# A change to a kernel

A Trainium2 kernel in raw Bass. Each change is traced through the code before it is run; then its result is given, and at the end why.

## The inputs

The reference program's inputs, by name, type and shape:

~~~text
L0_attn_x: float32 [32, 256, 128]
L0_attn_Wq: float32 [128, 128]
L0_attn_Wk: float32 [128, 128]
L0_attn_Wv: float32 [128, 128]
L0_attn_gate_w: float32 [128, 128]
L0_attn_gate_b: float32 [128]
L0_attn_p_w: float32 [128, 128]
L0_attn_p_b: float32 [128]
L0_attn_out_w: float32 [128, 128]
L0_attn_out_b: float32 [128]
L0_attn_clock_w: float32 [128, 16]
L0_attn_clock_b: float32 [16]
L0_attn_ln1_g: float32 [128]
L0_attn_ln1_b: float32 [128]
L0_attn_ln2_g: float32 [128]
L0_attn_ln2_b: float32 [128]
L0_attn_mlp_w1: float32 [128, 512]
L0_attn_mlp_b1: float32 [512]
L0_attn_mlp_w2: float32 [512, 128]
L0_attn_mlp_b2: float32 [128]
L0_ffn_centroids: float32 [8, 128]
L0_ffn_ln_g: float32 [8, 128]
L0_ffn_ln_b: float32 [8, 128]
L0_ffn_w1: float32 [8, 128, 512]
L0_ffn_b1: float32 [8, 512]
L0_ffn_w2: float32 [8, 512, 128]
L0_ffn_b2: float32 [8, 128]
L1_attn_W_in: float32 [128, 256]
L1_attn_conv_w: float32 [256, 1, 4]
L1_attn_conv_b: float32 [256]
L1_attn_W_x: float32 [256, 40]
L1_attn_W_dt: float32 [8, 256]
L1_attn_b_dt: float32 [256]
L1_attn_A_log: float32 [256, 16]
L1_attn_D: float32 [256]
L1_attn_W_out: float32 [256, 128]
L1_ffn_cn_w1: float32 [128, 128]
L1_ffn_cn_b1: float32 [128]
L1_ffn_cn_w2: float32 [128, 64]
L1_ffn_cn_b2: float32 [64]
L1_ffn_cn_w3: float32 [64, 32]
L1_ffn_cn_b3: float32 [32]
L1_ffn_cn_w4: float32 [32, 1]
L1_ffn_cn_b4: float32 [1]
L1_ffn_gc_w1: float32 [128, 64]
L1_ffn_gc_b1: float32 [64]
L1_ffn_gc_w2: float32 [64, 32]
L1_ffn_gc_b2: float32 [32]
L1_ffn_gc_w3: float32 [32, 1]
L1_ffn_gc_b3: float32 [1]
L1_ffn_adaptive_range: float32 [1]
~~~

## The kernel

This version passes the check below. Parts that the changes do not touch are left out, as marked.

~~~python
from contextlib import ExitStack, contextmanager
from itertools import count
import numpy as np
import concourse.bass as bass
from concourse import mybir
fp32 = mybir.dt.float32
bf16 = mybir.dt.bfloat16
i32 = mybir.dt.int32
ALU = mybir.AluOpType
ACT = mybir.ActivationFunctionType
AX = mybir.AxisListType
P = 128
SEQS, T, D = 32, 256, 128
# ... lines 14 to 17 left out
TS = STEP // P
H, DH = 16, 8
HS = 4
# ... lines 21 to 28 left out
DHV = DI // P
CYCLES = 3
EPS = 1e-5
LN2 = float(np.log(2.0))
QK_SHIFT = 20
EXP_LN = "natural_log_exp_and_others"
READ = 9 + 1 + 2
BIG = 1e30
EXPERT_SEMS = """loaded0 loaded1 loaded2 loaded3 loaded4 loaded5 sent0 sent1 sent2
            xn x_t xt_sb xl weights hidden relu_sb result passed w_passed
            o o_st mv mv2 ln rs nm on y2 y2_st xno"""
SCAN_SEMS = """
# ... lines 41 to 44 left out
ROT_SEMS = """
            sign st_in st_out mv_in mv_out ln rs total gc gc_sb base passed
            load0_0 load0_1 load0_2 load0_3 load1_0 load1_1 load1_2 load1_3 xl0 xl1 xl2 xl3 tin0 tin1 tin2 tin3 got0 got1 got2 got3
# ... lines 48 to 57 left out
def program(nc, dram, out):
    ctx = ExitStack()
    with ctx:
        def scratch(name, rows, cols):
            return nc.dram_tensor(name, [rows, cols], fp32, kind="Internal").ap()
# ... lines 63 to 70 left out
        def keep(name, shape, dtype=fp32):
            return ctx.enter_context(nc.sbuf_tensor(name, shape, dtype))
        c = dict(
            vec=keep("vec", [P, dram["vec"].shape[1]]),
            rows=keep("rows", [P, 2, P]),
            cent=keep("cent", [P, E]),
            w_c=keep("w_c", [P, dram["w_c"].shape[1]]),
            w_dt=keep("w_dt", [DR, DI]),
            w_conv=keep("w_conv", [P, TAPS, DI]),
            neg_a_r=keep("neg_a_r", [P, DHV, NS]),
            y_sel=keep("y_sel", [P, 4, 32]),
            w_bc=keep("w_bc", [P, 2, DHV, P]),
            consts=keep("consts", [P, dram["consts"].shape[1]]),
            ident_b=keep("ident_b", [P, P], bf16),
            mask_b=keep("mask_b", [P, 2, P], bf16),
            skip_diag=keep("skip_diag", [P, DHV, P]),
            b1_split=keep("b1_split", [P, P], bf16),
            b2_split=keep("b2_split", [P, D], bf16),
            strict_b=keep("strict_b", [P, P], bf16),
            ones_b=keep("ones_b", [P, P], bf16),
            row_no=keep("row_no", [P, 1]),
            fill=keep("fill", [P, E]),
            tile_col=keep("tile_col", [1, 3, ETILES], i32),
            pad_row=keep("pad_row", [1, E], i32),
        )
        layer0 = ctx.enter_context(ExitStack())
        for name, shape in (("w_a", [P, dram["w_a"].shape[1]]), ("w_1", [P, E * F]), ("w_2", [P, E * F])):
# ... lines 98 to 112 left out
        for name, width in W_C:
            c[name] = c["w_c"][:, at:at + width]
# ... lines 115 to 121 stand in the diff
        layer0.close()
        last_store = scan_layer(nc, d, c, psum, block, sems[1], lambda eng: experts_over(eng, sems[0]))
        rotation(nc, d, c, banks, out, block, sems[2], sems[1], last_store)
def split3(dve, chain, src, dst, hi, rest, mid, rows):
    chain(dve.tensor_copy(hi, src))
    chain(dve.tensor_tensor(rest, src, hi, ALU.subtract))
    chain(dve.tensor_copy(mid, rest))
    chain(dve.tensor_copy(dst[0:rows], hi))
# ... lines 130 to 136 stand in the diff
            f_st f_mv f_vv f_ln f_rs f_xn f_xl f_xl2 f_xlb f_xt f_xt_sb f_gate f_clock f_pre0 f_pre1 f_abs f_exp f_log f_u1 f_log1 f_back f_lost f_soft f_sp1
            f_p f_max f_shift f_nb f_pe f_sp f_cum f_clip f_gcp f_lgcp f_px f_pcs f_lpcs
            f_q f_qs f_sq f_ra f_rb f_rq f_ssq f_mq f_lq f_zq f_zq2 f_fq f_qt
            f_k f_ks f_sk f_ka f_kb f_rk f_ssk f_mk f_lk f_zk f_fk f_k1 f_k2 f_km f_v f_vaug
            s_score s_exp s_av s_avs s_tr s_rec s_o
            m_ot m_ot_sb m_ow m_x1 m_x1b m_st m_mv m_ln m_rs m_h m_ht m_ht_sb m_up m_gelu m_dn
            m_x2 m_st2 m_mv2 m_ln2 m_rs2 m_yn m_y1 m_st3 m_mv3 m_vv3 m_ln3 m_rs3 m_xl2
            m_x2t m_x2t_sb m_aff m_aff_sb
            r_dve r_hot r_neg r_exp r_rank r_pos r_slot r_passed r_sent0 r_sent1
            t_dve t_blank t_table t_pad
            p_a_log p_consts p_small p_e_vec p_expert p_scan p_later p_blank p_bias p_turned p_b1 p_b1_out p_b1_in p_b2 p_dve p_pool p_act""")
        sb = lambda name, shape, dtype=fp32: ctx.enter_context(nc.sbuf_tensor(name, shape, dtype))
        front = sb("front", [P, 5 * STEP])
# ... lines 150 to 172 left out
        rot_b = sb("rot_b", [P, STEP])
        factor = sb("factor", [P, STEP])
# ... lines 175 to 181 stand in the diff
        x_m = sb("x_m", [P, TS, D])
        xlb_m = sb("xlb_m", [P, TS, D])
        o_t = sb("o_t", [P, STEP])
        x1 = sb("x1", [P, TS, D])
        x1b = sb("x1b", [P, TS, D])
        stats_m = sb("m_stats", [P, TS, 6])
        mv_m = sb("m_mean_var", [P, TS, 2])
        ln_m = sb("m_ln", [P, TS])
        rs_m = sb("m_rstd", [P, TS])
        vv_m = sb("m_vv", [P, 2, TS])
        h_tok = sb("h_tok", [P, TS, D])
        h_t = sb("h_t", [P, STEP])
        g = sb("g", [P, FC, STEP])
        x2 = sb("x2", [P, TS, D])
        row = [sb(f"row{n}", [P, TS, RW]) for n in range(2)]
        xl2 = sb("xl2", [P, TS, D])
        hold = sb("a_hold", [P, 1])
        aff = sb("aff", [P, TS, E])
        best = sb("best", [P, TS])
        neg = sb("neg", [P, TS])
        first = sb("first", [P, TS])
# ... lines 203 to 215 left out
        of = sb("of", [1, ETILES])
        before = sb("before", [1, ETILES])
# ... lines 218 to 228 left out
        a_rows = early(P, DHV * NS * 8).rearrange("p (f n e) -> p f n e", f=DHV, n=NS)
        conv_rows = early(P, TAPS * DI).rearrange("p (t e) -> p t e", t=TAPS)
# ... lines 231 to 236 stand in the diff
        of_tile = lambda a: a.unsqueeze(2).to_broadcast([P, TS, D])
        cos = c["cos"].unsqueeze(1).to_broadcast([P, 2, T])
        sin = c["sin"].unsqueeze(1).to_broadcast([P, 2, T])
        rows = lambda ap, at: ap[bass.ds(at, STEP), :].rearrange("(j p) d -> p j d", p=P)
        w_down = c["w_down"].rearrange("p (c d) -> p c d", c=FC)
        def since(eng, sem, count):
            if not isinstance(count, int) or count > 0:
                eng.wait_ge(sem, count)
# ... lines 245 to 247 left out
        def sp_step(sp, k, half, p, ln, front, scores, late, mid, tail):
            reg = lambda v: v if isinstance(v, int) else sp.snap(v)
            one_on, two_back, three_back, stored = (reg(v) for v in (k + 1, k - 2, k - 3, k * 16 - 16))
            two_ahead, two_behind, three_behind, here = (
                reg(v) for v in (k * STEP + 2 * STEP, k * STEP - 2 * STEP, k * STEP - 3 * STEP, k * STEP))
            if not isinstance(k, int) or 0 <= k < PAIRS - 2:
                sp.wait_ge(s["f_xn"], one_on)
                sp.wait_ge(s["f_xl"], one_on)
                sp.dma_start(x_in[p][:, :, :], rows(dram["x"], two_ahead)).then_inc(x_loaded[p], 16)
            if mid:
                since(sp, s["m_x1"], two_back)
                sp.wait_ge(s["xlb_stored"], stored)
                sp.dma_start(xlb_m[:, :, :], rows(d["xlb"], two_behind)).then_inc(s["xlb_loaded"], 16)
            if tail:
                since(sp, s["m_y1"], three_back)
                sp.dma_start(x_m[:, :, :], rows(dram["x"], three_behind)).then_inc(s["xm_loaded"], 16)
# ... lines 264 to 266 left out
        def pe_step(pe, k, half, p, ln, front, scores, late, mid, tail):
# ... lines 268 to 270 left out
            def transposes(dst, src, sem):
                for j in range(TS):
                    last = pe.transpose(dst[:, j * P:(j + 1) * P], src[:, j, :], c["ident"])
                last.then_inc(sem, 1)
            def quad(n, u, par):
                b, v = n // HS, n % HS
                since(pe, s["s_exp"], u * 8 + n)
                if n == 0:
                    pe.wait_ge(s["f_qt"], u + 1)
                    pe.wait_ge(s["f_km"], u + 1)
                for st in range(HS):
                    qq, kk = q_t[par][32 * st:32 * st + 32, b * T:b * T + T], k_m[par][32 * st:32 * st + 32, v, b * T:b * T + T]
                    pe.matmul(RING[st][:, 0:T], kk[:, 0:P], qq, start=True, stop=True, tile_position=(32 * st, 0))
                for st in range(HS):
                    qq, kk = q_t[par][32 * st:32 * st + 32, b * T:b * T + T], k_m[par][32 * st:32 * st + 32, v, b * T:b * T + T]
                    pe.matmul(RING[st][:, T:T + P], kk[:, P:T], qq[:, P:T], start=False, stop=True,
# ... lines 287 to 294 stand in the diff
                if n == 0:
                    pe.wait_ge(s["f_vaug"], u + 1)
                if n % 2 == 0:
# ... lines 298 to 308 stand in the diff
            def back(i, u):
                pe.wait_ge(s["s_avs"], u * 4 + i + 1)
                for j in range(4):
                    last = pe.transpose(AV[:, j * P:(j + 1) * P], avs[:, j * P:(j + 1) * P], c["ident"])
                last.then_inc(s["s_tr"], 1)
            def bias(first, last):
                for e in range(first, last):
                    ins = pe.matmul(AV[0:E, :], lnb_eye[:, e, :], c["w_1"][:, e * F:(e + 1) * F], start=e == 0, stop=e == E - 1)
                if last == E:
                    ins.then_inc(s["p_bias"], 1)
            def turned():
                group_of = c["ones_blk"].rearrange("p (g e) -> p g e", e=8)[:, :, 0]
                for hf in range(DHV):
                    ins = pe.matmul(RING[3][:, hf * NS:(hf + 1) * NS], a_rows[:, hf, :, :].rearrange("p n e -> p (n e)"), group_of,
# ... lines 323 to 328 left out
            if tail:
                pe.wait_ge(s["m_h"], k - 2)
# ... lines 331 to 377 left out
            if k == 1:
                pe.wait_ge(s["p_dve"], READ)
# ... lines 380 to 395 left out
            if scores:
                quad(1, k - 1, q)
# ... lines 398 to 400 left out
            if scores:
                weigh(0, k - 1, q)
            if tail:
                pe.wait_ge(s["m_xl2"], k - 2)
                if ln:
                    pe.wait_ge(s["f_xt_sb"], k + 2)
                transposes(M, xl2, s["m_x2t"])
            if scores:
                weigh(1, k - 1, q)
                quad(2, k - 1, q)
            if tail:
                pe.wait_ge(s["m_x2t_sb"], k - 2)
                for j in range(TS):
                    last = pe.matmul(M[:, j * E:(j + 1) * E], o_t[:, j * P:(j + 1) * P], c["cent"][:, :], start=True, stop=True)
                last.then_inc(s["m_aff"], 1)
            if scores:
# ... lines 417 to 428 left out
            if mid:
                pe.wait_ge(s["s_o"], 8 * k - 8)
# ... lines 431 to 435 left out
            if tail:
# ... lines 437 to 441 left out
                pe.matmul(FA[:, 0:TS * E], c["strict_b"][:, :], hot.rearrange("p j e -> p (j e)"), start=True, stop=False,
                          skip_group_check=True)
                for j in range(TS):
                    last = pe.matmul(FA[:, (j + 1) * E:(TS + 1) * E].rearrange("p (j e) -> p j e", e=E), c["ones_b"][:, :],
                                     hot[:, j:j + 1, :].to_broadcast([P, TS - j, E]), start=False, stop=j == TS - 1,
                                     skip_group_check=True)
# ... lines 448 to 456 left out
            if scores:
                weigh(3, k - 1, q)
                quad(5, k - 1, q)
# ... lines 460 to 467 left out
            if scores:
                weigh(4, k - 1, q)
# ... lines 470 to 481 stand in the diff
                act.activation(avs[:, :], AV[:, :], ACT.Copy).then_inc(s["s_avs"], 1)
# ... lines 483 to 485 left out
            if tail:
                act.wait_ge(s["m_ht"], k - 2)
                since(act, s["m_up"], 4 * k - 12)
                act.activation(h_t[:, :], M[:, :], ACT.Identity, scale=c["ln2_g"], bias=c["ln2_b"]).then_inc(s["m_ht_sb"], 1)
            if scores:
                act.wait_ge(s["f_v"], k)
                since(act, s["s_av"], 8 * k - 16)
                act.activation(v_a[q][:, :, :, 0:DH], FA.rearrange("p (j h d) -> p j h d", j=TS, h=H), ACT.Copy).then_inc(s["f_vaug"], 1)
# ... lines 494 to 509 left out
            if ln:
# ... lines 511 to 514 left out
                act.activation(rs[q][:, :, :], vv[:, :, :], ACT.Exp, scale=-0.5).then_inc(s["f_rs"], 1)
# ... lines 516 to 528 left out
            if tail:
# ... lines 530 to 532 left out
                act.activation(rs_m[:, :], ln_m[:, :], ACT.Exp, scale=-0.5).then_inc(s["m_rs2"], 1)
            if front:
                act.wait_ge(s["f_abs"], k + 1)
                act.activation(mag[:, :, :], mag[:, :, :], ACT.Exp, scale=-1.0).then_inc(s["f_exp"], 1)
# ... lines 537 to 554 left out
            if tail:
                act.wait_ge(s["m_ln3"], k - 2)
                act.activation(row[q][:, :, RS0:RS1 + 1].rearrange("p j v -> p v j"), vv_m[:, :, :], ACT.Exp, scale=-0.5).then_inc(s["m_rs3"], 1)
# ... lines 558 to 560 left out
            if ln:
                act.wait_ge(s["f_xt"], k + 2)
                since(act, s["f_v"], k)
                act.activation(xt[q][:, :], M[:, :], ACT.Identity, scale=c["ln1_g"], bias=c["ln1_b"]).then_inc(s["f_xt_sb"], 1)
            if scores:
                exps(1, k - 1)
# ... lines 567 to 570 left out
            if tail:
                act.wait_ge(s["m_x2t"], k - 2)
                act.activation(o_t[:, :], M[:, :], ACT.Copy).then_inc(s["m_x2t_sb"], 1)
            if front:
                act.wait_ge(s["f_mq"], k + 1)
                act.activation(lnorm[:, :], lnorm[:, :], ACT.Ln, scale=2.0 ** QK_SHIFT).then_inc(s["f_lq"], 1)
                act.wait_ge(s["f_clip"], k + 1)
                since(act, s["f_zk"], k)
                act.activation(lgcp[:, :], cum[:, :], ACT.Exp, scale=-1.0).then_inc(s["f_gcp"], 1)
            if scores:
                av_copy(0, k - 1)
                exps(2, k - 1)
            if front:
                act.wait_ge(s["f_gcp"], k + 1)
                act.activation(lgcp[:, :], lgcp[:, :], ACT.Ln, bias=1e-8).then_inc(s["f_lgcp"], 1)
                act.wait_ge(s["f_pcs"], k + 1)
                act.activation(pcs[:, :], pcs[:, :], ACT.Ln, bias=1e-8).then_inc(s["f_lpcs"], 1)
            if scores:
                exps(3, k - 1)
            if front:
                act.wait_ge(s["f_zq2"], k + 1)
                act.activation(factor[:, :], factor[:, :], ACT.Exp, bias=0.5 * QK_SHIFT * LN2).then_inc(s["f_fq"], 1)
# ... lines 593 to 595 left out
            if front:
                act.wait_ge(s["f_mk"], k + 1)
                act.activation(lnorm[:, :], lnorm[:, :], ACT.Ln, scale=2.0 ** QK_SHIFT).then_inc(s["f_lk"], 1)
            if scores:
                exps(4, k - 1)
            if tail:
                act.wait_ge(s["r_neg"], k - 2)
                act.activation(neg[:, :], neg[:, :], ACT.Exp).then_inc(s["r_exp"], 1)
            if front:
                act.wait_ge(s["f_zk"], k + 1)
                act.activation(factor[:, :], factor[:, :], ACT.Exp, bias=0.5 * QK_SHIFT * LN2).then_inc(s["f_fk"], 1)
            if scores:
                av_copy(1, k - 1)
                exps(5, k - 1)
            if mid:
                act.wait_ge(s["m_mv"], k - 1)
                act.activation(ln_m[:, :], mv_m[:, :, 1], ACT.Ln, bias=EPS).then_inc(s["m_ln"], 1)
                act.wait_ge(s["m_ln"], k - 1)
# ... lines 614 to 620 stand in the diff
        prepared = [0]
        def dve_step(dve, k, half, p, ln, front, scores, late, mid, tail):
            q = 1 - p
            def prep(ins):
                prepared[0] += 1
                ins.then_inc(s["p_dve"], 1)
                dve.wait_ge(s["p_dve"], prepared[0])
            def heads_rec(i, u):
                dve.wait_ge(s["s_tr"], u * 4 + i + 1)
                dve.reciprocal(rec[:, :, :], AV.rearrange("q (n s w) -> q n s w", n=4, s=HS)[:, :, :, DH]).then_inc(s["s_rec"], 1)
            def heads_o(i, u, par):
                b, vp = i // 2, i % 2
                tr = AV.rearrange("q (v r s w) -> q v r s w", v=2, r=2, s=HS)
                dve.wait_ge(s["s_rec"], u * 4 + i + 1)
                if i == 0:
                    since(dve, s["m_ot"], u - 1)
                for r in range(2):
                    o = o_tok[par][:, 2 * b + r, :].rearrange("q (s v w) -> q s v w", s=HS, v=HS)[:, :, 2 * vp:2 * vp + 2, :].rearrange("q s v w -> q v s w")
                    w = rec.rearrange("q (v r) s -> q v r s", v=2)[:, :, r, :].unsqueeze(3).to_broadcast([P, 2, HS, DH])
                    dve.tensor_tensor(o, tr[:, :, r, :, 0:DH], w, ALU.mult).then_inc(s["s_o"], 1)
# ... lines 641 to 644 left out
            def bn_aggr(to, st, sem):
                dve.memset(hold[:, :], 0.0)
                for j in range(TS):
                    last = dve.bn_aggr(to[:, j, :], st[:, j, :])
                last.then_inc(sem, 1)
            def centred(dst, src, mean_var, rstd, sem):
                for j in range(TS):
                    last = dve.tensor_scalar(dst[:, j, :], src[:, j, :], mean_var[:, j, 0:1], rstd[:, j:j + 1], ALU.subtract, ALU.mult)
                last.then_inc(sem, 1)
            if tail:
                dve.wait_ge(s["m_rs"], k - 2)
                centred(h_tok, x1, mv_m, rs_m, s["m_h"])
            if ln:
                dve.wait_ge(x_loaded[q], 16 * half + 16 * (1 + p))
                since(dve, s["f_xl"], k)
                bn_stats(stats, x_in[q], s["f_st"])
# ... lines 661 to 668 left out
            if k == 1:
                dve.wait_ge(s["p_turned"], 1)
                prep(dve.tensor_copy(c["neg_a_r"][:, :, :], RING[3][:, 0:DHV * NS].rearrange("p (f n) -> p f n", f=DHV)))
                dve.wait_ge(s["p_bias"], 1)
                dve.tensor_tensor(b_1, AV[0:E, :], b_1, ALU.add).then_inc(s["p_b1"], 1)
# ... lines 674 to 692 left out
            if tail:
                dve.wait_ge(s["m_x1b"], k - 2)
# ... lines 695 to 715 left out
            if tail:
# ... lines 717 to 720 left out
                dve.tensor_tensor(row[q][:, :, 0:D], h_tok[:, :, :], x_m[:, :, :], ALU.add).then_inc(s["m_y1"], 1)
# ... lines 722 to 725 left out
            if late:
# ... lines 727 to 730 left out
            if late:
# ... lines 732 to 736 left out
                dve.scalar_tensor_tensor(pre[:, 0, :], pre[:, 0, :], 0.0, log[:, 0, :], ALU.max, ALU.add).then_inc(s["f_sp"], 1)
            if tail:
                dve.wait_ge(s["m_rs3"], k - 2)
                dve.scalar_tensor_tensor(row[q][:, :, NM0:NM1 + 1], mv_m[:, :, 0:1].to_broadcast([P, TS, 2]), -1.0,
                                         row[q][:, :, RS0:RS1 + 1], ALU.mult, ALU.mult)
                since(dve, s["m_x2t"], k - 3)
                centred(xl2, row[q][:, :, 0:D], mv_m, row[q][:, :, RS0], s["m_xl2"])
            if front:
                dve.wait_ge(s["f_sp"], k + 1)
                since(dve, s["f_gcp"], k)
                dve.tensor_tensor_scan(cum[:, :], c["reset"], pre[:, 0, :], 0.0, ALU.mult, ALU.add).then_inc(s["f_cum"], 1)
# ... lines 748 to 771 left out
            if tail:
                dve.wait_ge(s["r_dve"], 9 * k - 26)
                dve.tensor_tensor(hot_f[:, :, :], aff[:, :, :], best[:, :].unsqueeze(2).to_broadcast([P, TS, E]), ALU.is_ge).then_inc(s["r_dve"], 1)
# ... lines 775 to 778 left out
            if tail:
                dve.wait_ge(s["r_dve"], 9 * k - 25)
                dve.tensor_tensor(hot_f[:, :, :], hot_f[:, :, :], order[:, :].unsqueeze(1).to_broadcast([P, TS, E]), ALU.mult).then_inc(s["r_dve"], 1)
# ... lines 782 to 795 left out
            if tail:
                dve.wait_ge(s["r_rank"], k - 2)
                since(dve, s["r_pos"], k - 3)
                dve.tensor_tensor(pos[:, :, :], FA[:, 0:TS * E].rearrange("p (j e) -> p j e", e=E),
                                  c["fill"][:, :].unsqueeze(1).to_broadcast([P, TS, E]), ALU.add).then_inc(s["r_dve"], 1)
            if front:
# ... lines 802 to 805 left out
                dve.wait_ge(s["f_kb"], k + 1)
# ... lines 807 to 813 stand in the diff
                dve.wait_ge(s["r_hot"], k - 2)
                dve.tensor_tensor(pos[:, :, :], pos[:, :, :], hot[:, :, :], ALU.mult).then_inc(s["r_dve"], 1)
# ... lines 816 to 825 left out
            if mid:
# ... lines 827 to 829 left out
                dve.tensor_tensor(x1[:, :, :], tok(M), xlb_m[:, :, :], ALU.add).then_inc(s["m_x1"], 1)
                dve.wait_ge(s["m_x1"], k - 1)
# ... lines 832 to 842 left out
            if scores:
# ... lines 844 to 847 left out
            if scores:
                heads_o(1, k - 1, q)
            if tail:
# ... lines 851 to 854 left out
                dve.wait_ge(s["r_slot"], k - 2)
                dve.tensor_scalar(tok_f[:, :], tok_f[:, :], float(STEP), None, ALU.add).then_inc(s["r_dve"], 1)
        def pool_step(pool, k, half, p, ln, front, scores, late, mid, tail):
            q = 1 - p
            if front:
                pool.wait_ge(s["f_rs"], k + 1)
                since(pool, s["xlb_stored"], 16 * k)
                pool.tensor_tensor(xl[:, :, :], x_in[p][:, :, :], of_tile(mv[p][:, :, 0]), ALU.subtract).then_inc(s["f_xl"], 1)
            if tail:
                if front:
                    pool.wait_ge(s["f_nb"], k + 1)
                pool.wait_ge(s["m_x1"], k - 2)
                since(pool, s["m_x2"], k - 3)
                pool.tensor_tensor(x1b[:, :, :], x1[:, :, :], c["rows"][:, 1:2, :].to_broadcast([P, TS, D]), ALU.add).then_inc(s["m_x1b"], 1)
            if front:
                pool.wait_ge(s["f_xl"], k + 1)
                pool.tensor_tensor(xl[:, :, :], xl[:, :, :], of_tile(rs[p][:, 0, :]), ALU.mult).then_inc(s["f_xl2"], 1)
                pool.wait_ge(s["f_back"], k + 1)
                pool.tensor_tensor(mag[:, 1, :], mag[:, 1, :], one_up[:, :], ALU.subtract).then_inc(s["f_lost"], 1)
                pool.wait_ge(s["f_lost"], k + 1)
                pool.tensor_tensor(log[:, 1, :], log[:, 1, :], mag[:, 1, :], ALU.add).then_inc(s["f_soft"], 1)
            if tail:
                pool.wait_ge(s["r_slot"], k - 2)
                pool.sem_inc(s["r_passed"], 1)
                for j in range(TS):
                    pool.indirect_dma_start(out=d["rows_in"], out_offset=bass.IndirectOffsetOnAxis(ap=idx[q][:, j:j + 1], axis=0),
                                            in_=row[q][:, j, :], in_offset=None).then_inc(sent[q], 16)
            if front:
                pool.wait_ge(s["f_xl2"], k + 1)
                pool.tensor_tensor(xl[:, :, :], xl[:, :, :], c["rows"][:, 0:1, :].to_broadcast([P, TS, D]), ALU.add).then_inc(s["f_xlb"], 1)
# ... lines 885 to 897 left out
        def _(sp):
            sp.dma_start(neg_a, dram["a_log"]).then_inc(s["p_a_log"], 16)
            sp.dma_start(x_in[0][:, :, :], rows(dram["x"], 0)).then_inc(x_loaded[0], 16)
            sp.dma_start(c["consts"][:, :], dram["consts"]).then_inc(s["p_consts"], 16)
            sp.dma_start(e_vec[:, :], dram["e_vec"]).then_inc(s["p_e_vec"], 16)
            sp.dma_start(x_in[1][:, :, :], rows(dram["x"], STEP)).then_inc(x_loaded[1], 16)
            sp.dma_start(b_1, dram["b_1"]).then_inc(s["p_expert"], 16)
            sp.dma_start(conv_rows, dram["conv_w"]).then_inc(s["p_scan"], 16)
            sp.dma_start(c["w_c"][:, :], dram["w_c"]).then_inc(s["p_scan"], 16)
            sp.dma_start(c["w_1"][:, :], dram["w_1"]).then_inc(s["p_expert"], 16)
            steps(sp, sp_step, -1, 1)
            sp.dma_start(c["w_2"][:, :], dram["w_2"]).then_inc(s["p_later"], 16)
            sp.dma_start(c["w_dt"][:, :], dram["w_dt"]).then_inc(s["p_later"], 16)
# ... lines 911 to 915 left out
            for e in range(E):
                sp.dma_start(b_2[FC * e:FC * e + 1, :], dram["b_2"][e:e + 1, :]).then_inc(s["p_b2"], 16)
# ... lines 918 to 939 left out
        def _(act):
            act.dma_start(c["vec"][:, :], dram["vec"]).then_inc(s["p_small"], 16)
            act.dma_start(c["w_a"][:, :], dram["w_a"]).then_inc(s["p_small"], 16)
            act.dma_start(c["rows"][:, :, :], dram["rows"]).then_inc(s["p_small"], 16)
            act.dma_start(c["cent"][:, :], dram["cent"]).then_inc(s["p_small"], 16)
# ... lines 945 to 947 left out
            act.activation(neg_a, neg_a, ACT.Exp).then_inc(s["p_act"], 1)
# ... lines 949 to 960 left out
        def _(dve):
            def prep(ins):
                prepared[0] += 1
                ins.then_inc(s["p_dve"], 1)
                dve.wait_ge(s["p_dve"], prepared[0])
            for n in range(2):
                dve.memset(row[n][:, :, TOKEN + 1:], 0.0)
            for n in range(2):
                dve.memset(v_a[n][:, :, :, DH:DH + 1], 1.0)
                last = dve.memset(v_a[n][:, :, :, DH + 1:], 0.0)
            last.then_inc(s["ready"], 1)
            dve.wait_ge(s["p_a_log"], 16)
            prep(dve.tensor_scalar(neg_a, neg_a, 69.0, None, ALU.min))
# ... lines 974 to 976 left out
            prep(dve.tensor_tensor(lnb_eye, e_vec[:, E:2 * E].unsqueeze(2).to_broadcast([P, E, E]),
                                   c["eye8"].rearrange("p (a b) -> p a b", a=E), ALU.mult))
            prep(dve.memset(c["y_sel"][:, :, :], 0.0))
            prep(dve.tensor_reduce(of_eight, c["ident"].rearrange("p (n e) -> p e n", e=8), AX.X, ALU.add))
            dve.wait_ge(s["p_act"], 1)
            prep(dve.tensor_scalar(neg_a, neg_a, -1.0, None, ALU.mult))
            for hf in range(DHV):
                prep(dve.tensor_tensor(a_rows[:, hf, :, :], neg_a[:, hf, :].unsqueeze(2).to_broadcast([P, NS, 8]),
                                       of_eight.unsqueeze(1).to_broadcast([P, NS, 8]), ALU.mult))
            prep(dve.tensor_copy(c["ident_b"][:, :], c["ident"]))
            prep(dve.tensor_copy(c["mask_b"][:, :, :], c["mask"].unsqueeze(1).to_broadcast([P, 2, P])))
            dve.wait_ge(s["p_small"], 64)
            steps(dve, dve_step, 0, 2)
            prep(dve.tensor_reduce(above[:, :], c["strict"], AX.X, ALU.add))
            prep(dve.tensor_scalar(c["row_no"][:, :], above[:, :], -1.0, float(P - 1), ALU.mult, ALU.add))
            prep(dve.tensor_scalar(c["fill"][:, :], c["tile_no"][:, 0:E], float(CAP), None, ALU.mult))
            for j in range(TS):
                last = dve.tensor_scalar(tok_f[:, j:j + 1], c["row_no"][:, :], float(j * P), None, ALU.add)
            prep(last)
            prep(dve.tensor_scalar(order[:, :], c["tile_no"][:, 0:E], -1.0, float(E), ALU.mult, ALU.add))
# ... lines 997 to 1052 left out
        def _(pool):
# ... lines 1054 to 1065 left out
            pool.tensor_copy(c["sel"][:, :, :], c["sel_cols"].unsqueeze(2).to_broadcast([P, E * FC, P])).then_inc(s["p_pool"], 1)
# ... lines 1067 to 1074 left out
def experts(nc, d, c, banks, block, s):
    SLOTS = 4
    PASSES = ETILES // SLOTS
    ROWS = 6
    with ExitStack() as ctx:
        sb = lambda name, shape, dtype=fp32: ctx.enter_context(nc.sbuf_tensor(name, shape, dtype))
        slots = lambda name, shape, dtype=fp32: [sb(f"{name}{h}", shape, dtype) for h in range(SLOTS)]
        ring = lambda name, shape, dtype=fp32: [sb(f"{name}{h}", shape, dtype) for h in range(3)]
# ... lines 1083 to 1115 left out
        def _(pe):
# ... lines 1117 to 1119 left out
            def turned(n, j, first):
# ... lines 1121 to 1124 left out
                pe.transpose(XB[j % 2][:, 0:P], xn[j % SLOTS][:, :], c["ident"]).then_inc(s["x_t"], 1)
# ... lines 1126 to 1195 left out
        def _(act):
            def normed(m, sixth, x, j):
# ... lines 1198 to 1202 left out
                act.activation(xn[j][:, :], x[:, 0:D], ACT.Identity, scale=x[:, RS1:RS1 + 1], bias=x[:, NM1:NM1 + 1]).then_inc(s["xn"], 1)
            def one_pass(act, k, third, r, sixth, x, main, norm, again, finish):
                a = (r + 2) % 3
                for j in range(SLOTS):
# ... lines 1207 to 1212 left out
                    if j == 1 and (norm or finish):
# ... lines 1214 to 1219 left out
                        act.activation(rs[:, :], ln[:, :], ACT.Exp, scale=-0.5).then_inc(s["rs"], 1)
                    if main:
# ... lines 1222 to 1228 left out
                        act.activation(xl[r][:, j, :], row[:, 0:D], ACT.Identity, scale=row[:, RS0:RS0 + 1], bias=row[:, NM0:NM0 + 1]).then_inc(s["xl"], 1)
# ... lines 1230 to 1302 left out
def scan_layer(nc, d, c, psum, block, s, begin):
    with ExitStack() as ctx:
        RING, EARLY = 8, 5
        sb = lambda name, shape, dtype=fp32: ctx.enter_context(nc.sbuf_tensor(name, shape, dtype))
# ... lines 1307 to 1347 left out
        def since(eng, sem, count):
            if not isinstance(count, int) or count > 0:
                eng.wait_ge(sem, count)
# ... lines 1351 to 1366 left out
        def sp_step(sp, k, half, p, a, b, states, o, fin):
# ... lines 1368 to 1383 left out
            if b and k >= 2:
# ... lines 1385 to 1389 left out
                for i in range(2):
                    sp.dma_start(u_wide[:, i, :],
                                 d["u_rep"][DR * i:DR * i + DR, :].unsqueeze(0).to_broadcast([NS, DR, STEP])).then_inc(s["d_in"], 16)
        def pe_step(pe, k, half, p, a, b, states, o, fin):
            q, u = 1 - p, k - 2
            first = u * NS
            def u_row(n):
# ... lines 1397 to 1403 left out
                hf, r, st = group(n)
# ... lines 1405 to 1409 left out
            def d_row(n):
# ... lines 1411 to 1416 left out
                hf, r, st = group(n)
                for i in range(2):
                    at = 32 * (st + i)
                    since(pe, s["n_da"], 2 * first + (2 * n + i - 1))
                    pe.matmul(DL[i], sel[at:at + 32, r, :], delta[p if n < NS else q][at:at + 32, hf, :],
                              start=True, stop=True, tile_position=(at, 0)).then_inc(s["n_d"], 1)
            def y_quad(i):
# ... lines 1424 to 1426 left out
                if r == 0:
                    since(pe, s["n_yt"], 2 * u + hf)
                    pe.wait_ge(v_in[p], 16 * half)
                    pe.matmul(Y, c["skip_diag"][:, hf, :], xvs[p][:, hf, :], start=True, stop=False, skip_group_check=True).then_inc(s["n_skip"], 1)
# ... lines 1431 to 1515 left out
        def act_step(act, k, half, p, a, b, states, o, fin):
            q, u = 1 - p, k - 2
            first = u * NS
            def decays(n):
# ... lines 1520 to 1522 left out
                hf, r, st = group(n)
                for i in range(2):
                    g = 4 * (st + i) + r
                    act.wait_ge(s["n_d"], 2 * first + (2 * n + i + 1))
                    act.activation(decay[n % 4][:, i, :, 1:], seq(DL[i])[:, :, 1:], ACT.Exp,
                                   scale=c["neg_a_r"][:, hf, g:g + 1]).then_inc(s["n_da"], 1)
# ... lines 1529 to 1532 left out
            def softplus(hf, part):
                to = (slice(None), hf, slice(None))
                if part == 0:
# ... lines 1536 to 1538 left out
                    act.activation(mag[to], mag[to], ACT.Exp, scale=-1.0).then_inc(s["z_exp"], 1)
# ... lines 1540 to 1544 left out
            def item(n):
# ... lines 1546 to 1562 left out
                if n == 2 and fin:
                    act.wait_ge(s["w_sq"], k - 3)
                    act.activation(ln_w[:, :], ssq[:, :], ACT.Ln, bias=EPS, scale=1.0 / D).then_inc(s["w_ln"], 1)
                    act.wait_ge(s["w_ln"], k - 3)
                    act.activation(rs_w[:, :], ln_w[:, :], ACT.Exp, scale=-0.5).then_inc(s["w_rs"], 1)
# ... lines 1568 to 1619 left out
                if n == 14 and a and k:
                    act.wait_ge(s["a_abs"], k)
                    act.activation(mag[:, :, :], mag[:, :, :], ACT.Exp, scale=-1.0).then_inc(s["a_exp"], 1)
# ... lines 1623 to 1632 left out
        def dve_step(dve, k, half, p, a, b, states, o, fin):
            q, u = 1 - p, k - 2
            first = u * NS
            def drive(n):
# ... lines 1637 to 1641 left out
                dve.tensor_tensor(pair_of(BD[n % 2]), pair_of(BD[n % 2]),
                                  b_rep[p if n < NS else q][:, :].unsqueeze(1).to_broadcast([P, 2, STEP]), ALU.mult).then_inc(s["n_dbx"], 1)
# ... lines 1644 to 1744 left out
        def _(dve):
# ... lines 1746 to 1750 left out
            dve.tensor_reduce(row_of[:, :], c["ident"].rearrange("p (g m) -> p m g", g=4), AX.X, ALU.add).then_inc(s["made"], 1)
# ... lines 1752 to 1766 left out
def rotation(nc, d, c, banks, out, block, s_, scan, last_store):
    LANES = 4
# ... lines 1769 to 1771 left out
    with ExitStack() as ctx:
# ... lines 1773 to 1777 left out
        sb = lambda name, shape, dtype=fp32: ctx.enter_context(nc.sbuf_tensor(name, shape, dtype))
# ... lines 1779 to 1792 left out
        base = two("r_base", [P, 2 * LANES])
# ... lines 1794 to 1842 left out
        def pe_step(pe, s):
# ... lines 1844 to 1854 left out
            def net3(s, i, lane):
                if cycles(s):
                    pe.wait_ge(act_on[lane], 5 * nth(s, i) + 2)
                    pe.matmul(W[lane][0:64, 0:T], c["cn_w3"], net2_[lane][:, :], start=True, stop=True).then_inc(net_on[lane], 1)
# ... lines 1859 to 1960 left out
        def act_step(act, s):
# ... lines 1962 to 1965 left out
            def gelu2(s, i, lane):
                if cycles(s):
                    act.wait_ge(net_on[lane], NET * nth(s, i) + 2)
                    act.activation(net2_[lane][:, :], W[lane][:, 0:T], ACT.Gelu, bias=c["cn_b2"]).then_inc(act_on[lane], 1)
            def gelu3(s, i, lane):
                if cycles(s):
                    act.wait_ge(net_on[lane], NET * nth(s, i) + 3)
                    act.activation(net3_[lane][:, :], W[lane][0:64, 0:T], ACT.Gelu, bias=c["cn_b3"][0:64, :]).then_inc(act_on[lane], 1)
            def tanh(s, i, lane):
                if cycles(s):
                    act.wait_ge(net_on[lane], NET * nth(s, i) + 4)
                    act.activation(th[lane][:, :], W[lane][:, :], ACT.Tanh, bias=half_cn[:, :], scale=0.5).then_inc(act_on[lane], 1)
            def couple(s, i, lane):
                if cycles(s):
                    act.wait_ge(act_on[lane], 5 * nth(s, i) + 4)
                    if i == 0:
                        act.wait_ge(s_["base"], s + 1)
                    act.activation(th[lane][:, halves[0]], th[lane][:, halves[0]], ACT.Identity, scale=ar3[:, :],
                                   bias=base[s % 2][:, 2 * lane:2 * lane + 1]).then_inc(act_on[lane], 1)
# ... lines 1985 to 1999 left out
            def roots(s):
# ... lines 2001 to 2010 left out
                act.activation(rs[s % 2][:, lo:hi], ln[:, lo:hi], ACT.Exp, scale=-0.5).then_inc(s_["rs"], 1)
# ... lines 2012 to 2079 left out
        def dve_step(dve, s, nth_in, nth_out):
# ... lines 2081 to 2119 left out
            def base_of(s):
                if inward(s):
                    dve.wait_ge(s_["gc_sb"], GCN * (s + 2))
                    dve.tensor_scalar(base[(s + 1) % 2][:, :], gc3[:, :], ar7[:, :], tenth[:, :], ALU.mult, ALU.add).then_inc(s_["base"], 1)
            def couple(s, i, lane):
                if cycles(s):
                    dve.wait_ge(act_on[lane], 5 * nth(s, i) + 4)
                    if i == 0:
                        dve.wait_ge(s_["base"], s + 1)
# ... lines 2129 to 2218 left out
            dve.tensor_scalar(centre[:, :], c["ident"], 1.0 / D, None, ALU.subtract)
# ... lines 2220 to 2245 left out
def constants():
# ... lines 2247 to 2255 left out
    for to, of, by in ((0, 2, 1), (1, 3, -1), (2, 0, -1), (3, 1, 1)):
        twist[of * quarter + np.arange(quarter), to * quarter + np.arange(quarter)] = by
    parts = dict(
        ident=row == col, mask=np.where(row > col, -BIG, 0.0), ones_blk=row // DH == col // DH, strict=row < col,
# ... lines 2260 to 2313 left out
def kernel(**inputs):
# ... lines 2315 to 2318 left out
    arrays, dram = {}, {}
    for name, a in laid_out(inputs).items():
        a = np.ascontiguousarray(a)
        arrays[f"in_{name}_dram"] = a
        dram[name] = nc.dram_tensor(f"in_{name}_dram", a.shape, _mybir.dt.from_np(a.dtype), kind="ExternalInput").ap()
# ... lines 2324 to 2327 left out
~~~

## The check

Each version is built for the chip and then run in the instruction-level simulator with its race detector on. The run must end, and the outputs must be finite and agree with the reference within bounds. A version can fail by a data race, a semaphore race, a deadlock, NaN or inf, wrong values, a read of memory that it has not written, or a refusal by the build. The simulator fills memory that was never written with NaN and refuses most reads of bytes that still belong to an earlier tile.

## Change 1, to the kernel above

~~~diff
--- before.py
+++ after.py
@@ -115,7 +115,7 @@
             at += width
         psum = ctx.enter_context(nc.psum_tensor("bank", [P, 8 * 512], fp32))
         banks = [psum[:, n * 512:(n + 1) * 512] for n in range(8)]
-        attention(nc, dram, d, c, banks)
+        attention(nc, dram, d, c, psum, banks)
         sems = [semaphores(nc, ctx, name, names) for name, names in (("expert", EXPERT_SEMS), ("scan", SCAN_SEMS), ("rot", ROT_SEMS))]
         block = ctx.enter_context(nc.Block())
         experts(nc, d, c, banks, block, sems[0])
@@ -130,7 +130,7 @@
     chain(dve.tensor_copy(dst[64:64 + rows], mid))
     chain(dve.tensor_tensor(rest, rest, mid, ALU.subtract))
     chain(dve.tensor_copy(dst[96:96 + rows], rest))
-def attention(nc, dram, d, c, banks):
+def attention(nc, dram, d, c, psum, banks):
     with ExitStack() as ctx:
         s = semaphores(nc, ctx, "attn", """
             ready x_loaded0 x_loaded1 xlb_loaded xm_loaded xlb_stored
@@ -175,7 +175,7 @@
         q_t = [sb(f"q_t{n}", [P, STEP]) for n in range(2)]
         k_m = [sb(f"k_m{n}", [P, HS, STEP]) for n in range(2)]
         v_a = [sb(f"v_a{n}", [P, TS, H, 32]) for n in range(2)]
-        es = [sb(f"es{n}", [P, 3 * P]) for n in range(8)]
+        es = [sb(f"es{n}", [P, HS, 3 * P]) for n in range(2)]
         avs = sb("avs", [P, 512])
         rec = sb("rec", [P, 4, HS])
         o_tok = [sb(f"o_tok{n}", [P, TS, D]) for n in range(2)]
@@ -231,6 +231,7 @@
         b_1 = early(E, F)
         b_2, b_r, rest = (rot_b[0:E * FC, n * P:(n + 1) * P] for n in range(3))
         FA, FB, M, RING, AV = banks[0], banks[1], banks[2], banks[3:7], banks[7]
+        ring = psum[:, 3 * 512:7 * 512].rearrange("p (s w) -> p s w", s=HS)
         x_loaded = [s["x_loaded0"], s["x_loaded1"]]
         seq = lambda t: t.rearrange("p (b t) -> p b t", b=2)
         tok = lambda t: t.rearrange("p (j d) -> p j d", j=TS)
@@ -287,8 +288,8 @@
                               tile_position=(32 * st, 0), skip_group_check=True)
                 for st in range(HS):
                     diag = RING[st][:, 0:4 * P].rearrange("p (a b) -> p a b", a=2)[:, :, 0:P]
-                    pe.matmul(diag, c["ident_b"][:, :], c["mask_b"][:, :, :], start=False, stop=True,
-                              skip_group_check=True).then_inc(s["s_score"], 1)
+                    last = pe.matmul(diag, c["ident_b"][:, :], c["mask_b"][:, :, :], start=False, stop=True, skip_group_check=True)
+                last.then_inc(s["s_score"], 1)
             def weigh(n, u, par):
                 b, v = n // HS, n % HS
                 pe.wait_ge(s["s_exp"], u * 8 + n + 1)
@@ -298,11 +299,11 @@
                     since(pe, s["s_o"], u * 8 + n)
                 col = (v % 2) * T
                 for st in range(HS):
-                    e, dst = es[(n % 2) * HS + st], AV[32 * st:32 * st + 32, :]
+                    e, dst = es[n % 2][:, st, :], AV[32 * st:32 * st + 32, :]
                     pe.matmul(dst[:, col:col + T], v_a[par][:, 2 * b, HS * st + v, :], e[:, 0:T],
                               start=True, stop=True, tile_position=(0, 32 * st))
                 for st in range(HS):
-                    e, dst = es[(n % 2) * HS + st], AV[32 * st:32 * st + 32, :]
+                    e, dst = es[n % 2][:, st, :], AV[32 * st:32 * st + 32, :]
                     last = pe.matmul(dst[:, col + P:col + T], v_a[par][:, 2 * b + 1, HS * st + v, :], e[:, T:T + P],
                                      start=False, stop=True, tile_position=(0, 32 * st), skip_group_check=True)
                 last.then_inc(s["s_av"], 1)
@@ -470,12 +471,9 @@
         def act_step(act, k, half, p, ln, front, scores, late, mid, tail):
             q = 1 - p
             def exps(n, u):
-                for st in range(HS):
-                    act.wait_ge(s["s_score"], u * 32 + HS * n + st + 1)
-                    if st == 0:
-                        since(act, s["s_av"], u * 8 + n - 1)
-                    last = act.activation(es[(n % 2) * HS + st][:, :], RING[st][:, 0:3 * P], ACT.Exp, scale=DH ** -0.5)
-                last.then_inc(s["s_exp"], 1)
+                act.wait_ge(s["s_score"], u * 8 + n + 1)
+                since(act, s["s_av"], u * 8 + n - 1)
+                act.activation(es[n % 2][:, :, :], ring[:, :, 0:3 * P], ACT.Exp, scale=DH ** -0.5).then_inc(s["s_exp"], 1)
             def av_copy(i, u):
                 act.wait_ge(s["s_av"], u * 8 + 2 * i + 2)
                 since(act, s["s_tr"], u * 4 + i)
@@ -614,7 +612,7 @@
                 act.activation(rs_m[:, :], ln_m[:, :], ACT.Exp, scale=-0.5).then_inc(s["m_rs"], 1)
             if front:
                 act.wait_ge(s["f_k2"], k + 1)
-                since(act, s["s_score"], 32 * k - 32)
+                since(act, s["s_score"], 8 * k - 8)
                 for v in range(HS):
                     last = act.activation(k_m[p][:, v, :], rot_k[:, :], ACT.Copy, scale=c["head_mask"][:, v:v + 1])
                 last.then_inc(s["f_km"], 1)
@@ -807,7 +805,7 @@
                 dve.tensor_tensor(rot_k[:, :], rot_k[:, :], rot_b[:, :], ALU.add).then_inc(s["f_rk"], 1)
                 dve.wait_ge(s["f_fq"], k + 1)
                 dve.wait_ge(s["f_rq"], k + 1)
-                since(dve, s["s_score"], 32 * k - 32)
+                since(dve, s["s_score"], 8 * k - 8)
                 dve.tensor_tensor(q_t[p][:, :], rot[:, :], factor[:, :], ALU.mult).then_inc(s["f_qt"], 1)
             if tail:
                 dve.wait_ge(s["r_dve"], 9 * k - 22)
~~~

### Trace

1. Hunks in order.
- Line 115: `attention` also receives `psum`, the [P, 4096] fp32 tensor of which `banks` are slices.
- Line 130: the signature follows.
- Line 175: `es` goes from eight [P, 384] tiles to two [P, 4, 384] tiles.
- Line 231: new view `ring` over columns 1536 to 3583 of `psum`, shape [P, 4, 512].
- Line 287, `quad`: `s_score` rises once per quad, on the last mask matmul, not four times.
- Line 298, `weigh`: operands become `es[n % 2][:, st, :]`.
- Line 470, `exps`: one ACTIVATE over four banks replaces four. It waits for `u * 8 + n + 1`.
- Lines 614 and 807: the waits on `s_score` before the `k_m` and `q_t` writes become `8 * k - 8`.

2. Arguments. The call passes `(nc, dram, d, c, psum, banks)` and the definition takes them in that order. `psum` is created by `psum = ctx.enter_context(nc.psum_tensor("bank", [P, 8 * 512], fp32))`, before the call. The printed code shows no other call of `attention`.

3. Does `ring` name the same bytes as `RING`? `RING` is `banks[3:7]`, and bank n is `psum[:, n * 512:(n + 1) * 512]`. `ring` slices 1536:3584 and splits it with s=4, which makes w=512. Thus `ring[:, st, :]` is columns (3+st)*512 to (4+st)*512, exactly `RING[st]`. `FA`, `FB`, `M` (banks 0 to 2) and `AV` (bank 7) stay outside.

4. Space. Old: 8 * 384 * 4 = 12288 bytes per partition. New: 2 * 4 * 384 * 4 = 12288 bytes. There is no growth. The lines that define `early` are left out; those printed carve `b_2`, `b_r` and `rest` from `rot_b`, and no printed line outside the diff names `es`.

5. Is the new ACTIVATE legal? Input `ring[:, :, 0:3 * P]` is [128, 4, 384], with steps 512 and 1. Output `es[n % 2][:, :, :]` is [128, 4, 384] fp32 in SBUF. The shapes agree, and partitions come from dim 0 alone. The pattern crosses from one 2 KiB bank to the next. The one-bank limit belongs to a matmul output; the Trainium skill's "Advanced Engine Details and Errata" states that trn2 lets a single instruction read multiple PSUM banks. The free count is 1536 elements, below ScalarE's 4K PSUM limit. Scale remains an immediate, and no bias is passed, so no bias tile is needed.

6. Does the read meet unwritten PSUM? For each st, `RING[st][:, 0:T]` writes columns 0 to 255 and `RING[st][:, T:T + P]` writes 256 to 383. The mask adds onto 0 to 127 and 256 to 383. The ACTIVATE reads 0 to 383 of each bank, while 384 to 511, the gap in the stride, is skipped. All four banks are covered before the increment.

7. Does one increment on the last mask matmul cover banks 3, 4 and 5 as well as 6? The twelve matmuls of a quad are on TensorE: four for 0:T, four for T:T+P, four masks. The Trainium skill's "TensorE: Matmul & The Clock Gate" states that matmuls start and complete in program order, so a single increment on the last one is sound. It is attached to the matmul itself, not to a trailing nop. `last` is assigned in the mask loop at every st and is the st=3 instruction when `last.then_inc(s["s_score"], 1)` is traced. The same increment covers the reads of `q_t` and `k_m`.

8. Counts of `s_score`. Quads run n = 0 to 7 per step (`b, v = n // HS, n % HS`, with b below 2 and v below 4). Some of the calls, and some of the exps calls, fall in left-out lines; the old factor 32 = 8 * HS agrees with eight.
- u=0, n=0: quad raises it to 1; exps waits for 0+0+1 = 1.
- u=0, n=7: 8 against 8.
- u=7, n=3: 7*8+4 = 60; exps waits for 60.
- u=15, n=7: 128 against 128, with 32 sequences taken two per step.
Each wait needs exactly its own quad. An old-scale wait in left-out lines would stall, but the printed ones are all converted.

9. `k_m` and `q_t` reuse. At k=0, `8 * k - 8` is -8 and `since` skips; at k=1 it is 0 and skips. At k=2, p=0, the wait is for 8: all quads of u=0, run in step 1 except quads 6 and 7, which run in step 2, each with par = 0, the last readers of `q_t[0]` and `k_m[0]`. At k=8 it is 56, the end of u=6. At k=15 it is 112, the end of u=13, again the same parity. The old 32, 224 and 448 become 8, 56 and 112: the same instructions.

10. Can PE overwrite a bank while ACT reads it? `quad(n)` begins with `since(pe, s["s_exp"], u * 8 + n)`. For u=0, n=1 this is 1, reached when exps(0,0) completes. For u=1, n=0 it is 8, after exps(7,0). The increment is on the sole ACTIVATE, so all four bank reads have finished. In the other direction, ACT formerly started bank 3 after the first mask matmul, while PE wrote bank 4; now it starts after all four. The overlap between PE and ACT in the ring narrows.

11. Setup use of the ring: `turned` writes `RING[3]` and DVE copies it to `c["neg_a_r"]` at k==1. PE has `pe.wait_ge(s["p_dve"], READ)` there, which the diff leaves alone. The new exps(0,0) reads bank 6 only after quad(0,0). The exact place of that wait relative to quad(0,0) is partly left out, but the diff moves no PE instruction.

12. `es` reuse. `exps` keeps `since(act, s["s_av"], u * 8 + n - 1)`. For u=0, n=2 this is 1: weigh(0) done, the last reader of `es[0]`. For u=0, n=3 it is 2: weigh(1) done, for `es[1]`. For u=1, n=0 it is 7, meaning weigh(6) of u=0, which used `es[0]`. `s_av` is raised on the last of weigh's eight matmuls. The wait now stands before the sole write of all four sub-tiles.

13. Is `es` read after it is written? `pe.wait_ge(s["s_exp"], u * 8 + n + 1)` in weigh needs exps(n). `es[n % 2][:, st, :]` is [P, 384], from which `e[:, 0:T]` takes 0:256 and `e[:, T:T + P]` takes 256:384. Slot st holds the exponentials of `RING[st]`, matching `v_a[par][..., HS * st + v, :]`. Values equal the old ones.

14. A new wait cycle? exps(n) waits for the whole quad(n). Inside quad, all waits precede the first score matmul (`s_exp`, `f_qt`, `f_km`), and none stands between the st iterations that are printed. So PE reaches the fourth mask matmul without needing ACT's exp of the same n. For u=0: quad(0), exps(0), quad(1), weigh(0) advance in turn. No circle closes.

15. Weighing. The riskiest new access is the four-bank read in `exps`; it is legal on trn2 and ordered by `act.wait_ge(s["s_score"], u * 8 + n + 1)` before and by quad's `s_exp` wait after. What remains is an unseen `s_score` wait or an unseen use of `es`; nothing printed points to either. The forecast is that the version passes.

Verdict before the run: it passes the check (chance of passing: 92 in 100).

### Result

The version passed the check. It also gave the right result on a Trainium2 chip.

## Why change 1 passed

A near version was refused by the build:

~~~text
AssertionError: ran out of SBUF while allocating tensor before (dt.float32[1, 72]); need 288B, have 128B (base=229216, top=229344)
  line 2331, in kernel: program(nc, dram, out)
  line 117, in program: attention(nc, dram, d, c, psum, banks)
  line 216, in attention: before = sb("before", [1, ETILES])
  line 147, in <lambda>: sb = lambda name, shape, dtype=fp32: ctx.enter_context(nc.sbuf_tensor(name, shape, dtype))
~~~

From that version to this one (the hunks that bear on the fault; 12 others are left out):

~~~diff
--- before.py
+++ after.py
@@ -32,7 +32,6 @@
 LN2 = float(np.log(2.0))
 QK_SHIFT = 20
-SLOTS = 3
 EXP_LN = "natural_log_exp_and_others"
-READ = 7 + 1 + 2
+READ = 9 + 1 + 2
 BIG = 1e30
 EXPERT_SEMS = """loaded0 loaded1 loaded2 loaded3 loaded4 loaded5 sent0 sent1 sent2
@@ -83,4 +82,6 @@
             w_bc=keep("w_bc", [P, 2, DHV, P]),
             consts=keep("consts", [P, dram["consts"].shape[1]]),
+            ident_b=keep("ident_b", [P, P], bf16),
+            mask_b=keep("mask_b", [P, 2, P], bf16),
             skip_diag=keep("skip_diag", [P, DHV, P]),
             b1_split=keep("b1_split", [P, P], bf16),
@@ -175,5 +176,5 @@
         k_m = [sb(f"k_m{n}", [P, HS, STEP]) for n in range(2)]
         v_a = [sb(f"v_a{n}", [P, TS, H, 32]) for n in range(2)]
-        es = [sb(f"es{n}", [P, HS, 3 * P]) for n in range(SLOTS)]
+        es = [sb(f"es{n}", [P, HS, 3 * P]) for n in range(2)]
         avs = sb("avs", [P, 512])
         rec = sb("rec", [P, 4, HS])
@@ -182,5 +183,5 @@
         xlb_m = sb("xlb_m", [P, TS, D])
         o_t = sb("o_t", [P, STEP])
-        x1 = xlb_m
+        x1 = sb("x1", [P, TS, D])
         x1b = sb("x1b", [P, TS, D])
         stats_m = sb("m_stats", [P, TS, 6])
@@ -194,5 +195,5 @@
         x2 = sb("x2", [P, TS, D])
         row = [sb(f"row{n}", [P, TS, RW]) for n in range(2)]
-        xl2 = h_tok
+        xl2 = sb("xl2", [P, TS, D])
         hold = sb("a_hold", [P, 1])
         aff = sb("aff", [P, TS, E])
~~~

The change rests on an exact packing. Eight `[P, 3 * P]` tiles and two `[P, HS, 3 * P]` tiles both take 12288 bytes per partition. `ring` covers the same four banks as `RING`. One increment on the last mask matmul is enough because the Trainium skill's TensorE page says matmuls complete in program order. `act.wait_ge(s["s_score"], u * 8 + n + 1)` orders the four-bank read after that increment, and `since(pe, s["s_exp"], u * 8 + n)` holds the next overwrite.

Keeping two slots also keeps the space. In the near version `range(SLOTS)` adds a third tile: 4 * 384 * 4 = 6144 bytes. The aliases `x1 = xlb_m` and `xl2 = h_tok` give back 2 * 2048, and the absent `ident_b` and `mask_b` give back 256 + 512. The net is 1280 bytes more before `before`, which needs 288 and has 128, so it is 160 short. By the printed difference this version reaches `before` near base 227936 with 1408 bytes free, if unseen allocations are equal. The rule, that every live tensor must fit below the top, comes from the message.

The trace in hindsight. The forecast was right. Steps 5, 7, 10 and 12 decided it: a legal four-bank read, one completion for all four banks, and waits on both sides. Step 4's 12288 bytes recounts on both sides and is where the near version differs.

Step 9 says "all quads of u=0, run in step 1" except quads 6 and 7, which run in step 2; that rests on left-out lines, since the printed PE step reaches only `quad(5, k - 1, q)`. Steps 8 and 11 also rest partly on unseen lines. The pass settles the doubt about an unconverted `s_score` wait that would stall; the chip's right result supports the four-bank read.

To carry over. When per-bank activations are merged into one over several banks, check that the view names the same banks, that the single increment follows the last matmul, and that every wait on the rescaled semaphore is converted. Recount tile bytes times slots, since one more slot of the merged tile can overrun a nearly full SBUF.
